# A change to a kernel

A Trainium2 kernel in Tile. Each change is traced through the code before it is run; then its result is given, and at the end why.

## The inputs

The reference program's inputs, by name, type and shape:

~~~text
L0_attn_x: float32 [8, 512, 128]
L0_attn_Wq: float32 [128, 128]
L0_attn_bq: float32 [128]
L0_attn_Wk: float32 [128, 128]
L0_attn_bk: float32 [128]
L0_attn_Wv: float32 [128, 128]
L0_attn_bv: float32 [128]
L0_attn_Wo: float32 [128, 128]
L0_attn_bo: float32 [128]
L0_ffn_keys: float32 [16, 128]
L0_ffn_w1: float32 [16, 512, 128]
L0_ffn_b1: float32 [16, 512]
L0_ffn_w2: float32 [16, 128, 512]
L0_ffn_b2: float32 [16, 128]
L0_ffn_rw: float32 [16, 128]
L0_ffn_rb: float32 [16]
L1_attn_W_Q: float32 [512, 128]
L1_attn_W_K: float32 [512, 128]
L1_attn_W_V: float32 [512, 128]
L1_attn_W_g_w: float32 [512, 128]
L1_attn_W_g_b: float32 [512]
L1_attn_W_O: float32 [128, 512]
L1_attn_decay_log: float32 [8]
L1_ffn_router_w: float32 [128, 8]
L1_ffn_router_b: float32 [8]
L1_ffn_w1: float32 [8, 128, 1024]
L1_ffn_w2: float32 [8, 512, 128]
L2_attn_W1: float32 [128, 384]
L2_attn_b1: float32 [384]
L2_attn_Wp: float32 [128, 128]
L2_attn_bp: float32 [128]
L2_ffn_W_base: float32 [128, 128]
L2_ffn_b_base: float32 [128]
L2_ffn_Wd1: float32 [8, 128, 32]
L2_ffn_bd1: float32 [8, 32]
L2_ffn_Wd2: float32 [8, 32, 128]
L2_ffn_bd2: float32 [8, 128]
L2_ffn_Wa_down: float32 [8, 128, 64]
L2_ffn_ba_down: float32 [8, 64]
L2_ffn_Wa_up: float32 [8, 64, 128]
L2_ffn_ba_up: float32 [8, 128]
L3_attn_Wq: float32 [128, 128]
L3_attn_bq: float32 [128]
L3_attn_Wk: float32 [128, 128]
L3_attn_bk: float32 [128]
L3_attn_Wv: float32 [128, 128]
L3_attn_bv: float32 [128]
L3_attn_Wp: float32 [128, 128]
L3_attn_bp: float32 [128]
L3_attn_bias_table: float32 [249, 16]
L3_attn_temperature: float32 [1]
L3_ffn_Wr: float32 [128, 8]
L3_ffn_br: float32 [8]
L3_ffn_W1: float32 [8, 128, 128]
L3_ffn_b1: float32 [8, 128]
L3_ffn_W2: float32 [8, 128, 128]
L3_ffn_b2: float32 [8, 128]
~~~

## The kernel

This version passes the check below. Parts that the changes do not touch are left out, as marked.

~~~python
import math
from contextlib import ExitStack, nullcontext
from types import SimpleNamespace
import numpy as np
import concourse.bass as bass
import concourse.tile as tile
from concourse import mybir
from concourse._compat import with_exitstack
from concourse.masks import make_identity
F32 = mybir.dt.float32
BF16 = mybir.dt.bfloat16
F32R = mybir.dt.float32r
I32 = mybir.dt.int32
U32 = mybir.dt.uint32
# ... lines 15 to 18 left out
P = 128
NB = 8
T = 512
D = 128
NI = T // P
NH = 16
HG = 4
NG = NH // HG
HD = 8
MASKED = -1.0e30
SB = 256
NEG_BIG = 1.0e6
def blk(i, n=P):
    return slice(i * n, (i + 1) * n)
@with_exitstack
def network(ctx: ExitStack, tc: tile.TileContext, io: dict):
    nc = tc.nc
    const = ctx.enter_context(tc.tile_pool(name="const", bufs=1))
# ... lines 37 to 41 left out
    small = ctx.enter_context(tc.tile_pool(name="small", bufs=2))
    wk = ctx.enter_context(tc.tile_pool(name="wk", bufs=2))
    ps = ctx.enter_context(tc.tile_pool(name="ps", bufs=2, space=PSUM))
    def ps_pair(name):
        return ps.tile([P, 2, T], F32, tag="pair", name=name, bufs=3)
    def ps_acc(name):
        return ps.tile([P, T], F32, tag="one", name=name)
    def ps_mm(name):
        return ps.tile([P, T], F32, tag="one", name=name)
# ... lines 51 to 53 left out
    for b in range(NB):
        xb = const.tile([P, NI, D], F32, tag=f"x{b}", name=f"x{b}")
        nc.sync.dma_start(xb, io["x"][b].rearrange("(i p) d -> p i d", p=P))
        x.append(xb)
    xnT = [const.tile([D, T], F32, tag=f"xnT{b}", name=f"xnT{b}") for b in range(NB)]
    def load_attention(L):
        w = {}
        w["qk"] = aw.tile([D, 2, P], F32, tag="qk", name=f"qk{L}")
        nc.sync.dma_start(w["qk"], io[f"a{L}_qk"])
        w["bqk"] = aw.tile([P, 2], F32, tag="bqk", name=f"bqk{L}")
        nc.sync.dma_start(w["bqk"], io[f"a{L}_bqk"])
        w["vo"] = aw.tile([D, 2, D], F32, tag="vo", name=f"vo{L}")
        nc.sync.dma_start(w["vo"], io[f"a{L}_vo"])
        w["bv"] = aw.tile([P, D], F32, tag="bv", name=f"bv{L}")
        nc.sync.dma_start(w["bv"], bcast_rows(io[f"a{L}_bvo"], D))
        w["bo"] = aw.tile([P, D], F32, tag="bo", name=f"bo{L}")
        nc.sync.dma_start(w["bo"], bcast_rows(io[f"a{L}_bvo"], D, D))
        return w
    att_w = {0: load_attention(0)}
    ident = const.tile([P, P], F32, name="ident")
    make_identity(nc, ident)
    ident_bf = const.tile([P, P], BF16, name="ident_bf")
    make_identity(nc, ident_bf)
    ones = const.tile([P, P], F32, name="ones")
    nc.gpsimd.memset(ones, 1.0)
    mask_qk = const.tile([P, P], BF16, name="mask_qk")
    nc.gpsimd.memset(mask_qk, 0.0)
    nc.gpsimd.affine_select(
        mask_qk, mask_qk, pattern=[[-1, P]], compare_op=ALU.is_ge, fill=MASKED, base=0, channel_multiplier=1
# ... lines 83 to 95 stand in the diff
    pick32 = wk.tile([P, NG, P], F32, tag="oT", name="pick32")
    nc.gpsimd.memset(pick32, 0.0)
    for j in range(HG):
        for r in range(2):
            nc.gpsimd.affine_select(
                pick32, pick32, pattern=[[-2, NG], [0, P]], compare_op=ALU.not_equal, fill=1.0,
                base=-32 * j - r, channel_multiplier=1,
            )
    nc.gpsimd.tensor_copy(pick, pick32)
    def norm(L, b):
        st = small.tile([P, NI, 6], F32, tag="st", name=f"st{L}_{b}")
        mv = small.tile([P, NI, 2], F32, tag="mv", name=f"mv{L}_{b}")
        for i in range(NI):
# ... lines 109 to 120 stand in the diff
                xn[:, i, :], x[b][:, i, :], mv[:, i, 0:1], rt[:, i : i + 1], ALU.subtract, ALU.mult
            )
        return xn
    def turn_norm(L, b, xn):
        pt = ps_mm(f"xt{L}_{b}")
        for i in range(NI):
            nc.tensor.transpose(pt[:, blk(i)], xn[:, i, :], ident)
        nc.scalar.copy(xnT[b], pt)
    def add_transposed(b, dT, name):
        pt = ps_mm(name)
# ... lines 131 to 137 stand in the diff
        nc.vector.tensor_tensor(eq, lg, mx.unsqueeze(2).to_broadcast([P, n, 8]), ALU.is_equal)
        at = small.tile([P, n, 8], F32, tag=f"fm_at{n}", name=f"at_{name}")
# ... lines 140 to 146 stand in the diff
        st = {}
        if vpad is None:
            vpad = []
            for k in range(2):
                v = vd.tile([P, NI, NH, 32], F32, tag="vd", name=f"vpad{L}_{k}")
                nc.gpsimd.memset(v, 0.0)
                nc.gpsimd.memset(v[:, :, :, HD : HD + 1], 1.0)
                vpad.append(v)
        def project(b, s):
# ... lines 156 to 158 left out
            nc.tensor.matmul(pp, lhsT=w["qk"][:, s, :], rhs=xnT[b], start=True, stop=True)
            high = hl.tile([P, T], F32R, tag="high", name=f"high{n}")
            nc.scalar.activation(high, pp, AF.Identity, bias=w["bqk"][:, s : s + 1])
            low = hl.tile([P, T], F32R, tag="low", name=f"low{n}")
            nc.vector.scalar_tensor_tensor(
                low, pp, w["bqk"][:, s : s + 1], high.bitcast(F32), ALU.add, ALU.subtract
            )
            apart = dram.tile([NH, 4, HD, T], F32, tag=f"apart_{name}", name=f"apart{n}")
            for r, part in enumerate(order):
                nc.sync.dma_start(apart[:, r], (high, low)[part].bitcast(F32))
            st[b][name] = apart
        def values(b):
            v = vpad[b % 2]
            pv = ps_mm(f"v{L}_{b}")
            for j in range(NI):
                nc.tensor.matmul(pv[:, blk(j)], lhsT=xnT[b][:, blk(j)], rhs=w["vo"][:, 0, :], start=True, stop=True)
            nc.vector.tensor_tensor(
# ... lines 176 to 178 left out
                ALU.add,
            )
            nc.gpsimd.tensor_tensor(x[b], x[b], w["bo"].unsqueeze(1).to_broadcast([P, NI, D]), ALU.add)
        def behind(b, i):
            v = vpad[b % 2]
            if i == 0:
                st[b]["suf"] = wk.tile([P, NI, NH, HD + 1], F32, tag="suf", name=f"suf{L}_{b}")
# ... lines 186 to 286 left out
        def second_rest(b, g, j, pr):
# ... lines 288 to 305 left out
            if causal:
                nc.gpsimd.affine_select(
                    p[:, :, 0:P], p[:, :, 0:P], pattern=[[0, 2], [1, P]], compare_op=ALU.is_ge, fill=0.0,
                    base=0, channel_multiplier=-1,
# ... lines 310 to 325 left out
        def finish(b, g):
            n = f"{L}_{b}_{g}"
            o = st.pop((b, g))
            oT = wk.tile([P, T], F32, tag="oT", name=f"oT{n}")
            nc.scalar.copy(oT, o)
            st[b, g] = oT
        def divide(b, g):
# ... lines 333 to 335 left out
            for i in range(NI):
                nc.tensor.transpose(pt[:, blk(i)], oT[:, blk(i)], ident)
            ov = pt.rearrange("p (i h c) -> p i h c", i=NI, c=32)[:, :, :, 0 : HD + 1]
            if soft is not None:
                add = small.tile([P, NI, HG, HD + 1], F32, tag="add", name=f"add{n}")
                nc.vector.tensor_tensor(
                    add,
                    st[b]["suf"][:, :, blk(g, HG), :],
                    st[b]["eq"][:, :, g, :].unsqueeze(3).to_broadcast([P, NI, HG, HD + 1]),
                    ALU.mult,
                )
                tot = small.tile([P, NI, HG, HD + 1], F32, tag="tot", name=f"tot{n}")
                nc.vector.tensor_tensor(tot, ov, add, ALU.add)
                ov = tot
            rc = small.tile([P, NI, HG], F32, tag="rc", name=f"rc{n}")
            nc.vector.reciprocal(rc, ov[:, :, :, HD])
            nc.vector.tensor_tensor(
                st[b]["out"][:, :, blk(g, 32)].rearrange("p i (h c) -> p i h c", c=HD),
                ov[:, :, :, 0:HD],
                rc.unsqueeze(3).to_broadcast([P, NI, HG, HD]),
                ALU.mult,
            )
        def end(b):
            pt = ps_mm(f"att{L}_{b}")
            for i in range(NI):
                nc.tensor.transpose(pt[:, blk(i)], st[b]["out"][:, i, :], ident)
            st[b]["aT"] = wk.tile([D, T], F32, tag="aT", name=f"aT{L}_{b}", bufs=3)
            nc.scalar.copy(st[b]["aT"], pt)
        def add(b):
            aT = st[b]["aT"]
            po = ps_mm(f"po{L}_{b}")
            for i in range(NI):
                nc.tensor.matmul(po[:, blk(i)], lhsT=aT[:, blk(i)], rhs=w["vo"][:, 1, :], start=True, stop=True)
            nc.vector.tensor_tensor(x[b], x[b], po.rearrange("p (i d) -> p i d", i=NI), ALU.add)
        def begin(b, normed=False):
            st[b] = {"out": wk.tile([P, NI, D], F32, tag="at", name=f"at{L}_{b}", bufs=2)}
            st[b]["m"] = small.tile([P, NI, NG, HG], F32, tag="max", name=f"max{L}_{b}", bufs=3)
            if not normed:
                st[b]["xn"] = norm(L, b)
        def normed_turned(b):
            turn_norm(L, b, st[b].pop("xn"))
        return SimpleNamespace(**{k: v for k, v in locals().items() if callable(v) or k in ("L", "st", "vpad")})
    AHEAD = 5
    def usual(at, A, start, soft, norms=True):
# ... lines 380 to 386 stand in the diff
                at(u - 8, 7, A.project, b, 1)
                at(u - 4, 3, A.values, b)
                if soft:
                    for i in range(NI):
                        at(u - 3, 3 + i, A.behind, b, i)
            if start + b >= 1:
                at(u - 1, 0, A.maxima, b)
                at(u - 1, 5, A.turn_maxima, b)
            for g in range(NG):
                at(u + g + 1, 1, A.finish, b, g)
                at(u + g + 1, 2, A.divide, b, g)
            at(u + 4, 5, A.end, b)
            at(u + 4, 7, A.add, b)
    def run(layers, tasks, soft, normed=None):
        units = [(A, b, g) for A in layers for b in range(NB) for g in range(NG)]
        todo = {}
        def at(u, h, f, *args):
            todo.setdefault((u + h // 8, h % 8), []).append((f, args))
        for k, A in enumerate(layers):
            usual(at, A, k * NB * NG, soft[k], normed is None)
        tasks(at)
        A = layers[0]
        def now(u, h):
            for f, args in todo.pop((u, h), []):
                f(*args)
        with tc.manual_schedule(engines={mybir.EngineType.PE}):
            for b in range(2):
                A.begin(b)
                turn_norm(A.L, b, A.st[b]["xn"])
                if normed is not None:
                    normed(b, A.st[b]["xn"])
                for s in range(2):
                    A.project(b, s)
                if b == 0:
                    for g in range(NG):
                        A.load(0, g)
            for u in range(AHEAD):
                _, b, g = units[u]
                for h in range(8):
                    A.first(b, g, h // 2, h % 2)
                    A.first_rest(b, g, h // 2, h % 2)
                    if u == 1 and h == 0:
                        A.values(0)
                    if u == 1 and h == 4:
                        A.values(1)
                    if soft[0] and u in (2, 3) and h >= 4:
                        A.behind(u - 2, h - 4)
                    now(u - AHEAD, h)
                if u < 2:
                    A.load(1, u)
            A.maxima(0)
            A.turn_maxima(0)
            for u, (A, b, g) in enumerate(units):
# ... lines 440 to 443 left out
                for h in range(8):
                    if F:
                        F.first(fb, fg, h // 2, h % 2)
                    A.second(b, g, h // 2, 1 - h % 2)
                    if F:
                        F.first_rest(fb, fg, h // 2, h % 2)
                    A.second_rest(b, g, h // 2, 1 - h % 2)
                    if h >= 2:
                        A.weigh(b, g, h // 2 - 1, h % 2)
# ... lines 453 to 456 left out
            for h in range(2):
                A.weigh(b, g, NI - 1, h)
# ... lines 459 to 463 left out
    def experts(L, pool, E, K, logits, weigh_top, weights, hidden, out, store=False):
        NC = NB * NI
        NBLK = (NB * T * K + E * (SB - 1)) // SB
        xs_d = dram.tile([NBLK * SB, D], F32, tag=f"xs{L}", name=f"xs_d{L}", bufs=1)
        ys_d = dram.tile([NBLK * SB, D], F32, tag=f"ys{L}", name=f"ys_d{L}", bufs=1)
        ids = pool.tile([P, NC, K], F32, name=f"ids{L}", bufs=1)
        gates = pool.tile([P, NC, K], F32, name=f"gates{L}", bufs=1)
        rank = pool.tile([P, NC, E], F32, name=f"rank{L}", bufs=1)
        seen = pool.tile([P, 2, E], F32, name=f"seen{L}", bufs=1)
# ... lines 473 to 478 stand in the diff
        n = NBLK * SB * D // P
        flat = xs_d.rearrange("(p n) d -> p (n d)", p=P)
        for a in range(0, n, 2 * T):
            c = min(2 * T, n - a)
            nc.sync.dma_start(flat[:, a : a + c], zero.rearrange("p k t -> p (k t)")[:, :c])
        nc.gpsimd.memset(seen[:, 0], 0.0)
        def chosen(b):
            oh = pool.tile([P, NI, K, E], F32, tag="oh", name=f"oh{L}_{b}_{len(state)}", bufs=2)
            nc.vector.tensor_tensor(
                oh,
                iota[:, 0:E].unsqueeze(1).unsqueeze(1).to_broadcast([P, NI, K, E]),
                ids[:, blk(b, NI)].unsqueeze(3).to_broadcast([P, NI, K, E]),
                ALU.is_equal,
            )
# ... lines 493 to 500 stand in the diff
            nc.vector.tensor_copy(ids[:, blk(b, NI)], where[:, :, 0:K])
            weigh_top(b, lg, top, gates[:, blk(b, NI)])
            oh = chosen(b)
            if K == 1:
                state["oh", b] = oh.rearrange("p i k e -> p (i k) e")
            else:
                m = pool.tile([P, NI, E], F32, tag="m", name=f"m{L}_{b}", bufs=2)
                nc.vector.tensor_reduce(m, oh.rearrange("p i k e -> p i e k"), AX.X, ALU.add)
                state["oh", b] = m
        def count(b):
            m = state.pop(("oh", b)).rearrange("p i e -> p (i e)")
            pc = ps_mm(f"count{L}_{b}")
            n = NI * E
            nc.tensor.matmul(pc[:, :n], lhsT=earlier, rhs=m, start=True, stop=True)
            nc.tensor.matmul(pc[:, n : 2 * n], lhsT=ones, rhs=m, start=True, stop=True)
            for i in range(NI):
                c = b * NI + i
                nc.vector.tensor_tensor(rank[:, c], pc[:, i * E : (i + 1) * E], seen[:, c % 2], ALU.add)
                nc.vector.tensor_tensor(
                    seen[:, (c + 1) % 2], pc[:, n + i * E : n + (i + 1) * E], seen[:, c % 2], ALU.add
                )
        def plan():
# ... lines 523 to 542 stand in the diff
                nc.vector.tensor_tensor(
                    past, upto[:, 1:].unsqueeze(1).to_broadcast([P, c, E]),
                    iota[:, a : a + c].unsqueeze(2).to_broadcast([P, c, E]), ALU.is_le,
                )
                nc.vector.tensor_reduce(own[:, a : a + c], past, AX.X, ALU.add)
# ... lines 548 to 559 stand in the diff
            nc.sync.dma_start(xr, normed[b].rearrange("(i p) d -> p i d", p=P))
            state["xr", b] = xr
        def scatter(b, i):
            for k in range(K):
                ins = nc.gpsimd.indirect_dma_start(
                    out=xs_d, out_offset=bass.IndirectOffsetOnAxis(ap=slots[:, b * NI + i, k : k + 1], axis=0),
                    in_=state["xr", b][:, i, :], in_offset=None, bounds_check=NBLK * SB - 1, oob_is_err=False,
                ).ins
                tc.declare_no_dep(ins, group=f"scatter{L}", reason="distinct rows")
                tc.add_to_no_dep_group(f"scatter{L}", ins)
        def fetch(j):
            wt = pool.tile([P, weights.shape[2]], F32, tag="wt", name=f"wt{L}_{j}", bufs=2)
            with tc.issue_after(state["last"]) if j else nullcontext():
                e = nc.sync.value_load(owner[0:1, j : j + 1], min_val=0, max_val=E - 1)
                state["last"] = nc.sync.dma_start(wt, weights[bass.ds(e, 1)].rearrange("e p n -> p (e n)")).ins
            xs = pool.tile([P, 2, D], F32, tag="xs", name=f"xs{L}_{j}", bufs=2)
            nc.sync.dma_start(xs, xs_d[blk(j, SB)].rearrange("(k p) d -> p k d", p=P))
            state["wt", j], state["xs", j] = wt, xs
        def turn(j):
            xs = state.pop(("xs", j))
            pt = ps_mm(f"xst{L}_{j}")
            for k in range(2):
                nc.tensor.transpose(pt[:, blk(k)], xs[:, k, :], ident)
# ... lines 583 to 585 left out
        def inner(j):
            state["h", j] = hidden(j, state["wt", j], state.pop(("xsT", j)))
        def outer(j):
            wt, h = state.pop(("wt", j)), state.pop(("h", j))
            py = ps_mm(f"y{L}_{j}")
            for k in range(2):
                for f in range(4):
                    nc.tensor.matmul(
                        py[:, blk(k)], lhsT=h[:, f, blk(k)], rhs=out(wt)[:, f, :], start=(f == 0), stop=(f == 3)
                    )
            y = pool.tile([P, 2, D], F32, tag="y", name=f"y{L}_{j}", bufs=2)
            state["bias"](wt, y, py[:, :SB].rearrange("p (k d) -> p k d", k=2))
            nc.sync.dma_start(ys_d[blk(j, SB)].rearrange("(k p) d -> p k d", p=P), y)
        def gather(b, i):
            yk = pool.tile([P, K, D], F32, tag="yk", name=f"yk{L}_{b}_{i}", bufs=2)
            for k in range(K):
                nc.gpsimd.indirect_dma_start(
                    out=yk[:, k, :], out_offset=None, in_=ys_d,
                    in_offset=bass.IndirectOffsetOnAxis(ap=slots[:, b * NI + i, k : k + 1], axis=0),
                    bounds_check=NBLK * SB - 1, oob_is_err=False,
                )
            for k in range(K):
                nc.vector.scalar_tensor_tensor(
                    x[b][:, i, :], yk[:, k, :], gates[:, b * NI + i, k : k + 1], x[b][:, i, :], ALU.mult, ALU.add
                )
        return dict(
            route=route, count=count, plan=plan, place=place, scatter=scatter, fetch=fetch, turn=turn, inner=inner,
            outer=outer, gather=gather, blocks=NBLK, state=state,
        )
    kr = const.tile([D, 2, 16], F32, name="kr")
    nc.sync.dma_start(kr, io["f0_kr"])
    lb0 = const.tile([P, 16], F32, name="lb0")
    nc.sync.dma_start(lb0, bcast_rows(io["f0_rb"], 16))
    att_w[2] = load_attention(2)
    rw1 = const.tile([D, 8], F32, name="rw1")
    nc.sync.dma_start(rw1, io["f1_rw"])
    rb1 = const.tile([P, 8], F32, name="rb1")
    nc.sync.dma_start(rb1, bcast_rows(io["f1_rb"], 8))
    w5_1 = lay.tile([P, 4 * 512 + 4 * D], F32, tag="weights", name="w5_1")
    w4_1 = w5_1[:, : 4 * 512].rearrange("p (s o) -> p s o", s=4)
    nc.sync.dma_start(w4_1, io["a1_w"])
    wo_1 = w5_1[:, 4 * 512 :].rearrange("p (k d) -> p k d", k=4)
    nc.sync.dma_start(wo_1, io["a1_wo"])
    ngb = const.tile([P, 4], F32, name="ngb")
    nc.sync.dma_start(ngb, io["a1_gb"])
    nc.vector.tensor_scalar(ngb, ngb, -1.0, None, ALU.mult)
    dec = const.tile([P, 8], F32, name="dec")
    nc.sync.dma_start(dec, bcast_rows(io["a1_decay"], 8))
    ksq = const.tile([D, 16], F32, name="ksq")
    nc.vector.tensor_tensor(ksq, kr[:, 0, :], kr[:, 0, :], ALU.mult)
    pk = ps_mm("ksq")
    nc.tensor.matmul(pk[:, :16], lhsT=ones, rhs=ksq, start=True, stop=True)
    nc.vector.tensor_tensor(lb0, lb0, pk[:, :16], ALU.subtract)
    kw = const.tile([D, 16], F32, name="kw")
    nc.vector.scalar_tensor_tensor(kw, kr[:, 0, :], 2.0, kr[:, 1, :], ALU.mult, ALU.add)
    def logits0(b):
# ... lines 642 to 654 stand in the diff
        nc.vector.tensor_reduce(sm, sh, AX.X, ALU.add)
        nc.vector.reciprocal(sm, sm)
        nc.vector.tensor_tensor(gates, sh, sm.unsqueeze(2).to_broadcast([P, NI, 4]), ALU.mult)
    m0 = tc.tile_pool(name="m0", bufs=1)
    pool0 = m0.__enter__()
    def hidden0(j, wt, xsT):
        s = ps_pair(f"h0_{j}").rearrange("p k (l t) -> p (k l) t", l=2)
        h = pool0.tile([P, 4, SB], F32, tag="h", name=f"h0_{j}", bufs=2)
        for f in range(4):
            nc.tensor.matmul(s[:, f, :], lhsT=wt[:, blk(f)], rhs=xsT, start=True, stop=True)
        for f in range(4):
            nc.scalar.activation(h[:, f, :], s[:, f, :], AF.Gelu, bias=wt[:, 8 * P + f : 8 * P + f + 1])
        return h
    def bias0(wt, y, py):
        b2 = wt[:, 8 * P + 4 : 9 * P + 4]
        nc.vector.tensor_tensor(y, py, b2.unsqueeze(1).to_broadcast([P, 2, D]), ALU.add)
    moe0 = experts(
        0, pool0, 16, 4, logits0, weigh_top0, io["f0_w"], hidden0,
        lambda wt: wt[:, 4 * P : 8 * P].rearrange("p (f d) -> p f d", f=4),
    )
    moe0["state"]["bias"] = bias0
    def more0(at):
# ... lines 677 to 679 left out
        def turn_next(b):
            xn = m["state"].pop(("xn", b))
# ... lines 682 to 694 left out
        for j in range(m["blocks"]):
# ... lines 696 to 700 left out
        t = t0 + 3 * m["blocks"] // 2 + 3
        for b in range(NB):
            for i in range(NI):
                at(0, t + b, m["gather"], b, i)
        for b in range(2):
            at(b + 2 - AHEAD, 0, m["route"], b)
            at(b + 2 - AHEAD, 4, m["count"], b)
    run([attention(0, att_w[0], True, 1.0 / math.sqrt(HD))], more0, [False], lambda b, xn: keep_normed(0, b, xn))
    m0.__exit__(None, None, None)
    m1 = tc.tile_pool(name="m1", bufs=1)
    pool1 = m1.__enter__()
    decay = pool1.tile([P, 8, T], F32, name="decay", bufs=1)
    da = const.tile([P, 8], F32, name="da")
    nc.vector.scalar_tensor_tensor(da, dec, -1.0, dec, ALU.mult, ALU.min)
    de = const.tile([P, 8], F32, name="de")
    nc.scalar.activation(de, da, AF.Exp)
    dl = const.tile([P, 8], F32, name="dl")
    nc.scalar.activation(dl, de, AF.Ln, bias=1.0)
    lng = const.tile([P, 8], F32, name="lng")
    nc.vector.scalar_tensor_tensor(lng, dec, 0.0, dl, ALU.min, ALU.subtract)
    since = wk.tile([P, T], F32, tag="aT", name="since", bufs=3)
    nc.gpsimd.iota(since, pattern=[[1, T]], base=0, channel_multiplier=-1, allow_small_or_imprecise_dtypes=True)
    nc.vector.tensor_scalar(since, since, 0.0, None, ALU.max)
    for h in range(8):
        nc.scalar.activation(decay[:, h, :], since, AF.Exp, scale=lng[:, h : h + 1])
        nc.gpsimd.affine_select(
            decay[:, h, :], decay[:, h, :], pattern=[[1, T]], compare_op=ALU.is_ge, fill=0.0, base=0,
            channel_multiplier=-1,
        )
    def logits1(b):
# ... lines 731 to 743 stand in the diff
        nc.vector.tensor_reduce(sm, sh, AX.X, ALU.add)
        nc.vector.reciprocal(gates, sm.unsqueeze(2))
    def hidden1(j, wt, xsT):
        h = pool1.tile([P, 4, SB], F32, tag="h", name=f"h1_{j}", bufs=2)
        s = []
        for k in range(2):
            s.append(ps_pair(f"h1_{j}_{k}").rearrange("p k (l t) -> p (k l) t", l=2))
            for f in range(4):
                nc.tensor.matmul(s[k][:, f, :], lhsT=wt[:, blk(4 * k + f)], rhs=xsT, start=True, stop=True)
        nc.scalar.activation(h, s[0], AF.Silu)
        nc.vector.tensor_tensor(h, h, s[1], ALU.mult)
        return h
    moe1 = experts(
        1, pool1, 8, 1, logits1, weigh_top1, io["f1_w"], hidden1,
        lambda wt: wt[:, 8 * P : 12 * P].rearrange("p (f d) -> p f d", f=4),
    )
    moe1["state"]["bias"] = lambda wt, y, py: nc.scalar.copy(y, py)
# ... lines 761 to 767 left out
    def lin_first(b, c):
        n = f"1_{b}_{c}"
        if c == 0:
            v = vd.tile([P, NI, 512], F32, tag="vd", name=f"v{n}")
            for j in range(NI):
                pv = ps_mm(f"v{n}_{j}")
                nc.tensor.matmul(pv, lhsT=xnT[b][:, blk(j)], rhs=w4_1[:, 2, :], start=True, stop=True)
# ... lines 775 to 777 left out
        for s, tag in ((0, "high"), (1, "low")):
            pq = ps_mm(f"qk{n}_{s}")
            nc.tensor.matmul(pq, lhsT=w4_1[:, s, blk(c)], rhs=xnT[b], start=True, stop=True)
# ... lines 781 to 784 left out
            nc.vector.scalar_tensor_tensor(t, pq, 0.0, lo, ALU.max, ALU.add)
            qk.append(t)
        pg = ps_mm(f"g{n}")
        nc.tensor.matmul(pg, lhsT=w4_1[:, 3, blk(c)], rhs=xnT[b], start=True, stop=True)
        eg = hl.tile([P, T], F32, tag="mT", name=f"eg{n}")
        nc.scalar.activation(eg, pg, AF.Exp, bias=ngb[:, c : c + 1], scale=-1.0)
        return qk[0], qk[1], eg
    def lin_second(b, c, qT, kT, eg):
# ... lines 793 to 796 left out
        for j in range(NI):
# ... lines 798 to 805 left out
            a = wk.tile([P, 2, T], F32, tag="p", name=f"a{n}_{j}", bufs=4)
            nc.vector.tensor_tensor(a[:, :, :width], s[:, :, :width], decay[:, 2 * c : 2 * c + 2, :width], ALU.mult)
            for k in range(2):
                r = 64 * k
                nc.tensor.matmul(
                    num[r : r + 64, q0:T],
                    lhsT=v[:, j, blk(2 * c + k, 64)],
# ... lines 813 to 824 left out
        nc.vector.tensor_scalar(dn, den, 1e-6, None, ALU.add)
        nc.vector.scalar_tensor_tensor(dn, eg, 1.0, dn, ALU.add, ALU.mult)
        nc.vector.reciprocal(dn, dn)
        nc.vector.tensor_tensor(y[c], num, dn, ALU.mult)
        if c == 3:
            po = ps_acc(f"po{n}")
            for k in range(4):
                nc.tensor.matmul(po, lhsT=wo_1[:, k, :], rhs=y[k], start=(k == 0), stop=(k == 3))
            dT = wk.tile([D, T], F32, tag="oT", name=f"dT{n}")
            nc.scalar.copy(dT, po)
# ... lines 835 to 838 left out
    for u, (b, c) in enumerate(units):
# ... lines 840 to 846 left out
        for i in range(NI):
            moe1["scatter"](b, i)
    for j in range(moe1["blocks"]):
        for step in ("fetch", "turn", "inner", "outer"):
            moe1[step](j)
    for b in range(NB):
        for i in range(NI):
            moe1["gather"](b, i)
# ... lines 855 to 861 stand in the diff
        cut[k] = f2[:, at : at + n]
# ... lines 863 to 872 stand in the diff
    nc.sync.dma_start(fb2, io["f2_b"])
    bad = const.tile([64, 8], F32, name="bad")
    nc.sync.dma_start(bad, io["f2_bad"])
    cap = const.tile([P, NI], F32, name="cap")
    nc.gpsimd.memset(cap, NEG_BIG * math.sqrt(HD))
    nc.gpsimd.affine_select(
        cap, cap, pattern=[[P, NI]], compare_op=ALU.not_equal, fill=3.0e38, base=-(T - 1), channel_multiplier=1
    )
    nbig = const.tile([P, 1], F32, name="nbig")
    nc.gpsimd.memset(nbig, -NEG_BIG)
    later = const.tile([P, P], F32, name="later")
    nc.gpsimd.memset(later, 1.0)
    nc.gpsimd.affine_select(
        later, later, pattern=[[-1, P]], compare_op=ALU.is_gt, fill=0.0, base=0, channel_multiplier=1
    )
    layer2 = attention(2, att_w[2], True, 1.0 / math.sqrt(HD), soft=(cap, nbig, later))
    def choose_of(out, w, oh, name):
        nc.vector.tensor_scalar(out, w[:, 0, :], oh[:, 0:1], None, ALU.mult)
        for e in range(1, 8):
            nc.vector.scalar_tensor_tensor(out, w[:, e, :], oh[:, e : e + 1], out, ALU.mult, ALU.add)
    def pick_column(w, oh, n, name):
        t = small.tile([n, 8], F32, tag="pc", name=f"pc_{name}")
        nc.vector.tensor_tensor(t, w, oh, ALU.mult)
        c = small.tile([n, 1], F32, tag="pcs", name=f"pcs_{name}", bufs=6)
        nc.vector.tensor_reduce(c, t, AX.X, ALU.add)
        return c
    f2s = {}
    def experts_hidden(b, k):
        if k == 0:
            f2s[b] = {"h": l3.tile([P, 2, T], F32, tag="rh", name=f"rh2_{b}")}
            f2s[b]["sq"] = small.tile([P, 8], F32, tag="sq", name=f"sq2_{b}")
        s = ps_mm(f"rh2_{b}_{k}")
        nc.tensor.matmul(s, lhsT=cut["d1"][:, blk(k)], rhs=xnT[b], start=True, stop=True)
# ... lines 906 to 917 stand in the diff
        pl = ps_mm(f"loss{n}")
# ... lines 919 to 943 stand in the diff
        f2s["d", b] = l3.tile([D, T], F32, tag="dT", name=f"dT2_{b}")
        nc.scalar.activation(f2s["d", b], po, AF.Identity, bias=bu)
    def adapter_add(b):
        add_transposed(b, f2s.pop(("d", b)), f"xd2_{b}")
    last = const.tile([P, NH], F32, name="last")
    nc.sync.dma_start(last, bcast_rows(io["a3_last"], NH))
    hk = [l3.tile([P, NH, 256], F32R, name=f"hk{k}") for k in range(2)]
    for g in range(NG):
        part = wk.tile([P, HG, 256], F32, tag="p", name=f"hk{g}", bufs=4)
        nc.sync.dma_start(part, bass.AP(io["a3_rev"].tensor, 1 + 384 * HG * g, [[1, P], [384, HG], [1, 256]]))
        nc.gpsimd.tensor_tensor(part, part, last[:, blk(g, HG)].unsqueeze(2).to_broadcast([P, HG, 256]), ALU.subtract)
        nc.gpsimd.tensor_copy(hk[0][:, blk(g, HG)], part)
        nc.gpsimd.tensor_tensor(hk[1][:, blk(g, HG)], part, hk[0][:, blk(g, HG)].bitcast(F32), ALU.subtract)
    anti32 = wk.tile([P, P], F32, tag="oT", name="anti32")
    nc.gpsimd.memset(anti32, 0.0)
    nc.gpsimd.affine_select(
        anti32, anti32, pattern=[[1, P]], compare_op=ALU.not_equal, fill=1.0, base=-(P - 1), channel_multiplier=1
    )
    anti = const.tile([P, P], F32R, name="anti")
    nc.gpsimd.tensor_copy(anti, anti32)
    rsc = const.tile([P, 1], F32, name="rsc")
    nc.sync.dma_start(rsc, bcast_rows(io["a3_temp"], 1))
    nc.vector.tensor_scalar(rsc, rsc, 0.1, 10.0, ALU.max, ALU.min)
    nc.vector.tensor_scalar(rsc, rsc, float(np.sqrt(np.float32(D))), None, ALU.mult)
    nc.vector.reciprocal(rsc, rsc)
    w3 = l3.tile([D, 2, 8, D], F32, name="w3")
    for s in range(2):
        nc.sync.dma_start(w3[:, s], io[f"f3_w{s + 1}"].rearrange("e d f -> d e f"))
    b3 = const.tile([P, 2, 8], F32, name="b3")
    nc.sync.dma_start(b3, io["f3_b"])
    wr3 = const.tile([D, 8], F32, name="wr3")
    nc.sync.dma_start(wr3, io["f3_wr"])
    br3 = const.tile([P, 8], F32, name="br3")
    nc.sync.dma_start(br3, bcast_rows(io["f3_br"], 8))
    layer3 = attention(3, att_w[3], False, rsc, bias=(anti, *hk), vpad=layer2.vpad)
    f3s = {}
    def choose(b):
        n = f"3_{b}"
        xw = small.tile([D, 8], F32, tag="xw", name=f"xw{n}")
        nc.vector.tensor_scalar(xw, wr3, xnT[b][:, 0:1], None, ALU.mult)
        pc = ps_mm(f"sc{n}")
        nc.tensor.matmul(pc[:, :8], lhsT=ones, rhs=xw, start=True, stop=True)
        sc = small.tile([P, 1, 8], F32, tag="sc", name=f"sc{n}")
        nc.vector.tensor_tensor(sc[:, 0, :], pc[:, :8], br3, ALU.add)
        oh0, _ = first_max(sc, 1, f"a{n}")
# ... lines 989 to 1020 stand in the diff
        nc.sync.dma_start(io["out"][b].rearrange("(i p) d -> p i d", p=P), x[b])
# ... lines 1022 to 1042 stand in the diff
    return {
        f"a{L}_qk": np.stack([wq, wk], 1),
        f"a{L}_bqk": np.stack([bq, bk], 1),
        f"a{L}_vo": np.stack([wv, wo], 1),
        f"a{L}_bvo": np.stack([bv, bo]),
    }
def layouts(i):
    a = {"x": i["L0_attn_x"]}
    q = {k[8:]: v for k, v in i.items() if k.startswith("L0_attn_")}
# ... lines 1052 to 1054 left out
    c = q["b1"].reshape(NH, 3, HD)
    ws = [w[:, :, s].reshape(D, D) for s in range(3)]
    cs = [c[:, s].reshape(D) for s in range(3)]
    a |= attention_layout(2, ws[0], cs[0], ws[1], cs[1], ws[2], cs[2], q["Wp"], q["bp"])
# ... lines 1059 to 1064 left out
    a["f0_w"] = np.concatenate(
        [
            q["w1"].transpose(0, 2, 1),
            q["w2"].transpose(0, 2, 1).reshape(16, 4, P, D).transpose(0, 2, 1, 3).reshape(16, P, 4 * D),
            q["b1"].reshape(16, 4, P).transpose(0, 2, 1),
            np.broadcast_to(q["b2"][:, None, :], (16, P, D)),
# ... lines 1071 to 1085 left out
    a |= {"f2_base": q["W_base"], "f2_d1": q["Wd1"], "f2_d2": q["Wd2"], "f2_ad": q["Wa_down"], "f2_au": q["Wa_up"]}
# ... lines 1087 to 1091 left out
    a |= {"f3_w1": q["W1"], "f3_w2": q["W2"], "f3_b": np.stack([q["b1"].T, q["b2"].T], 1)}
    a |= {"f3_wr": q["Wr"], "f3_br": q["br"]}
    return a
def kernel(**inputs):
# ... lines 1096 to 1098 left out
    arrays, io = {}, {}
    for name, v in layouts({k: np.asarray(v) for k, v in inputs.items()}).items():
        v = np.ascontiguousarray(v)
        arrays[f"in_{name}"] = v
        io[name] = nc.dram_tensor(f"in_{name}", v.shape, mybir.dt.from_np(v.dtype), kind="ExternalInput").ap()
    io["out"] = nc.dram_tensor("out", (NB, T, D), F32, kind="ExternalOutput").ap()
# ... lines 1105 to 1108 left out
~~~

## The check

Each version is built for the chip and then run in the instruction-level simulator with its race detector on. The run must end, and the outputs must be finite and agree with the reference within bounds. A version can fail by a data race, a semaphore race, a deadlock, NaN or inf, wrong values, a read of memory that it has not written, or a refusal by the build. The simulator fills memory that was never written with NaN and refuses most reads of bytes that still belong to an earlier tile. Tile gives a tile its slot at its first write; tiles of one tag take their slots in the order in which the code first writes them, while other ready work may be reordered; a deadlock over slots is found when the kernel is built. The race detector takes semaphore waits and drains, with what follows from them, as order. Queue order serves between TensorE's matmuls and transposes, except in the row-tile case below; on another engine it does not order a compute instruction's write after an earlier compute instruction's read, whatever the distance. It also counts as data races, when nothing orders them, two engines on one PSUM bank and 32-partition quadrant, reads included; two matmuls from different row tiles of one tiling mode into one bank and quadrant; and two Pool instructions in which different Q7 cores both read or both write the same 16 partitions, the cores being counted from each operand's start partition. A wait on an engine's compute instruction covers its earlier compute instructions. Most reads of SBUF or PSUM bytes last written under another tensor's name are refused, padding included.

## Change 1, to the kernel above

~~~diff
--- before.py
+++ after.py
@@ -83,13 +83,6 @@
     )
     iota8 = const.tile([P, 8], F32, name="iota8")
     nc.gpsimd.iota(iota8, pattern=[[1, 8]], base=-8, channel_multiplier=0, allow_small_or_imprecise_dtypes=True)
-    iota = const.tile([P, P], F32, name="iota")
-    nc.gpsimd.iota(iota, pattern=[[1, P]], base=0, channel_multiplier=0, allow_small_or_imprecise_dtypes=True)
-    earlier = const.tile([P, P], F32, name="earlier")
-    nc.gpsimd.memset(earlier, 1.0)
-    nc.gpsimd.affine_select(
-        earlier, earlier, pattern=[[1, P]], compare_op=ALU.is_gt, fill=0.0, base=0, channel_multiplier=-1
-    )
     nmx = const.tile([P, NI, P], F32, name="nmx")
     nc.gpsimd.memset(nmx, 0.0)
     pick = const.tile([P, NG, P], F32R, name="pick")
@@ -109,12 +102,8 @@
             nc.vector.bn_stats(st[:, i, :], x[b][:, i, :])
         for i in range(NI):
             nc.vector.bn_aggr(mv[:, i, :], st[:, i, :])
-        rs = small.tile([P, NI], F32, tag="rs", name=f"rs{L}_{b}")
-        nc.vector.tensor_scalar(rs, mv[:, :, 1], 1e-5, None, ALU.add)
-        ri = small.tile([P, NI], F32, tag="ri", name=f"ri{L}_{b}")
-        nc.vector.reciprocal(ri, rs)
         rt = small.tile([P, NI], F32, tag="rt", name=f"rt{L}_{b}")
-        nc.scalar.activation(rt, ri, AF.Sqrt)
+        nc.gpsimd.tensor_scalar(rt, mv[:, :, 1], 1e-5, -0.5, ALU.add, ALU.pow)
         xn = wk.tile([P, NI, D], F32, tag="aT", name=f"xn{L}_{b}", bufs=3)
         for i in range(NI):
             nc.vector.tensor_scalar(
@@ -131,7 +120,7 @@
         for i in range(NI):
             nc.tensor.transpose(pt[:, blk(i)], dT[:, blk(i)], ident)
         nc.vector.tensor_tensor(x[b], x[b], pt.rearrange("p (i d) -> p i d", i=NI), ALU.add)
-    def first_max(lg, n, name):
+    def first_max(lg, n, name, tag=""):
         mx = small.tile([P, n], F32, tag=f"fm_mx{n}", name=f"mx_{name}")
         nc.vector.tensor_reduce(mx, lg, AX.X, ALU.max)
         eq = small.tile([P, n, 8], F32, tag=f"fm_eq{n}", name=f"eq_{name}")
@@ -140,7 +129,7 @@
         nc.vector.tensor_tensor(at, eq, iota8.unsqueeze(1).to_broadcast([P, n, 8]), ALU.mult)
         mn = small.tile([P, n], F32, tag=f"fm_mn{n}", name=f"mn_{name}")
         nc.vector.tensor_reduce(mn, at, AX.X, ALU.min)
-        oh = small.tile([P, n, 8], F32, tag=f"fm_oh{n}", name=f"oh_{name}")
+        oh = small.tile([P, n, 8], F32, tag=f"fm_oh{n}{tag}", name=f"oh_{name}")
         nc.vector.tensor_tensor(oh, at, mn.unsqueeze(2).to_broadcast([P, n, 8]), ALU.is_equal)
         return oh, mx
     def attention(L, w, causal, scale, bias=None, soft=None, vpad=None):
@@ -380,7 +369,7 @@
         for b in range(NB):
             u = start + 4 * b
             if start + b >= 2:
-                at(u - 8, 0, A.begin, b, not norms)
+                at(u - 8, 0 if start == 0 else -4, A.begin, b, not norms)
                 if norms:
                     at(u - 8, 4, A.normed_turned, b)
                 at(u - 8, 6, A.project, b, 0)
@@ -473,6 +462,13 @@
         slots = pool.tile([P, NC, K], I32, name=f"slots{L}", bufs=1)
         first_slot = pool.tile([P, E], F32, name=f"first_slot{L}", bufs=1)
         owner = pool.tile([P, NBLK], I32, name=f"owner{L}", bufs=1)
+        iota = pool.tile([P, P], F32, name=f"iota{L}", bufs=1)
+        nc.gpsimd.iota(iota, pattern=[[1, P]], base=0, channel_multiplier=0, allow_small_or_imprecise_dtypes=True)
+        earlier = pool.tile([P, P], F32, name=f"earlier{L}", bufs=1)
+        nc.gpsimd.memset(earlier, 1.0)
+        nc.gpsimd.affine_select(
+            earlier, earlier, pattern=[[1, P]], compare_op=ALU.is_gt, fill=0.0, base=0, channel_multiplier=-1
+        )
         state = {}
         zero = wk.tile([P, 2, T], F32, tag="p", name=f"zero{L}", bufs=4)
         nc.gpsimd.memset(zero, 0.0)
@@ -493,8 +489,8 @@
             return oh
         def route(b):
             lg = logits(b)
-            top = small.tile([P, NI, 8], F32, tag="top", name=f"top{L}_{b}")
-            where = small.tile([P, NI, 8], U32, tag="where", name=f"where{L}_{b}")
+            top = pool.tile([P, NI, 8], F32, tag="top", name=f"top{L}_{b}", bufs=2)
+            where = pool.tile([P, NI, 8], U32, tag="where", name=f"where{L}_{b}", bufs=2)
             for i in range(NI):
                 nc.vector.max(top[:, i], lg[:, i])
                 nc.vector.max_index(where[:, i], top[:, i], lg[:, i])
@@ -523,20 +519,20 @@
             total = seen[:, NC % 2]
             most = NB * T // SB
             more = pool.tile([P, E, most], F32, tag="oh", name=f"more{L}", bufs=2)
-            edge = small.tile([P, most], F32, tag="edge", name=f"edge{L}")
+            edge = pool.tile([P, most], F32, tag="edge", name=f"edge{L}", bufs=2)
             nc.vector.tensor_scalar(edge, iota[:, 0:most], float(SB), None, ALU.mult)
             nc.vector.tensor_tensor(
                 more, total.unsqueeze(2).to_broadcast([P, E, most]),
                 edge.unsqueeze(1).to_broadcast([P, E, most]), ALU.is_gt,
             )
-            blocks = small.tile([P, E], F32, tag="blocks", name=f"blocks{L}")
+            blocks = pool.tile([P, E], F32, tag="blocks", name=f"blocks{L}", bufs=2)
             nc.vector.tensor_reduce(blocks, more, AX.X, ALU.add)
-            upto = small.tile([P, E + 1], F32, tag="upto", name=f"upto{L}")
+            upto = pool.tile([P, E + 1], F32, tag="upto", name=f"upto{L}", bufs=2)
             nc.vector.memset(upto[:, 0:1], 0.0)
             for e in range(E):
                 nc.vector.tensor_tensor(upto[:, e + 1 : e + 2], upto[:, e : e + 1], blocks[:, e : e + 1], ALU.add)
             nc.vector.tensor_scalar(first_slot, upto[:, 0:E], float(SB), None, ALU.mult)
-            own = small.tile([P, NBLK], F32, tag="own", name=f"own{L}")
+            own = pool.tile([P, NBLK], F32, tag="own", name=f"own{L}", bufs=2)
             for a in range(0, NBLK, 40):
                 c = min(40, NBLK - a)
                 past = wk.tile([P, c, E], F32, tag="p", name=f"past{L}_{a}", bufs=4)
@@ -548,12 +544,12 @@
             nc.vector.tensor_scalar(owner, own, float(E - 1), None, ALU.min)
         def place(b):
             oh = chosen(b)
-            at = small.tile([P, NI, E], F32, tag="at", name=f"at{L}_{b}")
+            at = pool.tile([P, NI, E], F32, tag="at", name=f"at{L}_{b}", bufs=2)
             nc.vector.tensor_tensor(
                 at, rank[:, blk(b, NI)], first_slot.unsqueeze(1).to_broadcast([P, NI, E]), ALU.add
             )
             nc.vector.tensor_tensor(oh, oh, at.unsqueeze(2).to_broadcast([P, NI, K, E]), ALU.mult)
-            sl = small.tile([P, NI, K], F32, tag="sl", name=f"sl{L}_{b}")
+            sl = pool.tile([P, NI, K], F32, tag="sl", name=f"sl{L}_{b}", bufs=2)
             nc.vector.tensor_reduce(sl, oh, AX.X, ALU.add)
             nc.vector.tensor_copy(slots[:, blk(b, NI)], sl)
             xr = pool.tile([P, NI, D], F32, tag="xr", name=f"xr{L}_{b}", bufs=2)
@@ -642,13 +638,13 @@
         pl = ps_mm(f"lg0_{b}")
         for i in range(NI):
             nc.tensor.matmul(pl[:, i * 16 : (i + 1) * 16], lhsT=xnT[b][:, blk(i)], rhs=kw, start=True, stop=True)
-        lg = small.tile([P, NI, 16], F32, tag="lg", name=f"lg0_{b}")
+        lg = pool0.tile([P, NI, 16], F32, tag="lg", name=f"lg0_{b}", bufs=2)
         nc.vector.tensor_tensor(
             lg, pl[:, : NI * 16].rearrange("p (i e) -> p i e", e=16), lb0.unsqueeze(1).to_broadcast([P, NI, 16]), ALU.add
         )
         return lg
     def weigh_top0(b, lg, top, gates):
-        sh = small.tile([P, NI, 4], F32, tag="sh", name=f"sh0_{b}")
+        sh = pool0.tile([P, NI, 4], F32, tag="sh", name=f"sh0_{b}", bufs=2)
         nc.vector.tensor_tensor(sh, top[:, :, 0:4], top[:, :, 0:1].to_broadcast([P, NI, 4]), ALU.subtract)
         nc.scalar.activation(sh, sh, AF.Exp)
         sm = small.tile([P, NI], F32, tag="sm", name=f"sm0_{b}")
@@ -731,13 +727,13 @@
         pl = ps_mm(f"lg1_{b}")
         for i in range(NI):
             nc.tensor.matmul(pl[:, i * 8 : (i + 1) * 8], lhsT=xnT[b][:, blk(i)], rhs=rw1, start=True, stop=True)
-        lg = small.tile([P, NI, 8], F32, tag="lg", name=f"lg1_{b}")
+        lg = pool1.tile([P, NI, 8], F32, tag="lg", name=f"lg1_{b}", bufs=2)
         nc.vector.tensor_tensor(
             lg, pl[:, : NI * 8].rearrange("p (i e) -> p i e", e=8), rb1.unsqueeze(1).to_broadcast([P, NI, 8]), ALU.add
         )
         return lg
     def weigh_top1(b, lg, top, gates):
-        sh = small.tile([P, NI, 8], F32, tag="sh", name=f"sh1_{b}")
+        sh = pool1.tile([P, NI, 8], F32, tag="sh", name=f"sh1_{b}", bufs=2)
         nc.vector.tensor_tensor(sh, lg, top[:, :, 0:1].to_broadcast([P, NI, 8]), ALU.subtract)
         nc.scalar.activation(sh, sh, AF.Exp)
         sm = small.tile([P, NI], F32, tag="sm", name=f"sm1_{b}")
@@ -855,7 +851,7 @@
     m1.__exit__(None, None, None)
     l3 = ctx.enter_context(tc.tile_pool(name="l3", bufs=1))
     att_w[3] = load_attention(3)
-    sizes = [("base", D), ("d1", 256), ("d2", 256), ("ad", 8 * 64), ("au", 8 * D)]
+    sizes = [("base", D), ("d1", 256), ("ad", 8 * 64), ("au", 8 * D)]
     f2 = lay.tile([P, sum(n for _, n in sizes)], F32, tag="weights", name="f2")
     cut, at = {}, 0
     for k, n in sizes:
@@ -863,10 +859,12 @@
         at += n
     nc.sync.dma_start(cut["base"], io["f2_base"])
     nc.sync.dma_start(cut["d1"].rearrange("p (e h) -> p e h", e=8), io["f2_d1"].rearrange("e d h -> d e h"))
-    nc.sync.dma_start(cut["d2"].rearrange("p (k d) -> p k d", k=2), io["f2_d2"].rearrange("(k e) h d -> (e h) k d", k=2))
+    d2 = l3.tile([P, 8, D], F32, name="d2")
+    nc.gpsimd.memset(d2, 0.0)
+    for e in range(8):
+        nc.sync.dma_start(d2[blk(e % 4, 32), e], io["f2_d2"][e])
     nc.sync.dma_start(cut["ad"].rearrange("p (e r) -> p e r", e=8), io["f2_ad"].rearrange("e d r -> d e r"))
     nc.sync.dma_start(cut["au"][:64].rearrange("p (e o) -> p e o", e=8), io["f2_au"].rearrange("e r o -> r e o"))
-    d2 = cut["d2"].rearrange("p (k d) -> p k d", k=2)
     ad = cut["ad"].rearrange("p (e r) -> p e r", e=8)
     au = cut["au"][:64].rearrange("p (e o) -> p e o", e=8)
     fb2 = const.tile([P, 19], F32, name="fb2")
@@ -906,12 +904,14 @@
         nc.vector.tensor_scalar(f2s[b]["h"][:, k, :], s, fb2[:, 1 + k : 2 + k], 0.0, ALU.add, ALU.max)
     def loss_of(b, e):
         n = f"2_{b}_{e}"
-        r = 32 * (e % 4)
         s = ps_mm(f"rc{n}")
-        nc.tensor.matmul(s, lhsT=d2[r : r + 32, e // 4, :], rhs=f2s[b]["h"][r : r + 32, e // 4, :], start=True, stop=True)
+        nc.tensor.matmul(s, lhsT=d2[:, e, :], rhs=f2s[b]["h"][:, e // 4, :], start=True, stop=True)
         rc = l3.tile([P, T], F32, tag="df", name=f"df{n}", bufs=2)
-        nc.scalar.activation(rc, s, AF.Identity, bias=fb2[:, 3 + e : 4 + e])
-        nc.gpsimd.tensor_tensor(rc, rc, xnT[b], ALU.subtract)
+        if e % 2:
+            nc.vector.scalar_tensor_tensor(rc, s, fb2[:, 3 + e : 4 + e], xnT[b], ALU.add, ALU.subtract)
+        else:
+            nc.scalar.activation(rc, s, AF.Identity, bias=fb2[:, 3 + e : 4 + e])
+            nc.gpsimd.tensor_tensor(rc, rc, xnT[b], ALU.subtract)
         nc.scalar.activation(rc, rc, AF.Square, accum_out=f2s[b]["sq"][:, e : e + 1])
     def best(b):
         n = f"2_{b}"
@@ -919,25 +919,29 @@
         nc.tensor.matmul(pl[:, :8], lhsT=ones, rhs=f2s[b]["sq"], start=True, stop=True)
         neg = small.tile([P, 1, 8], F32, tag="neg", name=f"neg{n}")
         nc.vector.tensor_scalar(neg[:, 0, :], pl[:, :8], -1.0 / (T * D), None, ALU.mult)
-        oh, _ = first_max(neg, 1, f"l{n}")
-        oh = oh[:, 0, :]
-        wd = wk.tile([D, 64], F32, tag="wd", name=f"wd{n}", bufs=1)
-        choose_of(wd, ad, oh, n)
-        wu = wk.tile([64, D], F32, tag="wu", name=f"wu{n}", bufs=1)
-        choose_of(wu, au, oh[:64], n)
-        bd = pick_column(bad, oh[:64], 64, f"bd{n}")
+        oh, _ = first_max(neg, 1, f"l{n}", tag="l")
+        f2s[b] = {"oh": oh[:, 0, :]}
+    def adapter_in(b):
+        n, oh = f"2_{b}", f2s[b]["oh"]
+        f2s[b]["wd"] = wk.tile([D, 64], F32, tag="wd", name=f"wd{n}", bufs=1)
+        choose_of(f2s[b]["wd"], ad, oh, n)
+        f2s[b]["bd"] = pick_column(bad, oh[:64], 64, f"bd{n}")
+    def adapter_up(b):
+        n, oh = f"2_{b}", f2s[b]["oh"]
+        f2s[b]["wu"] = wk.tile([64, D], F32, tag="wu", name=f"wu{n}", bufs=1)
+        choose_of(f2s[b]["wu"], au, oh[:64], n)
         bu = pick_column(fb2[:, 11:19], oh, P, f"bu{n}")
         nc.vector.tensor_tensor(bu, bu, fb2[:, 0:1], ALU.add)
-        f2s[b] = (wd, wu, bd, bu)
+        f2s[b]["bu"] = bu
     def adapter_hidden(b):
-        wd, _, bd, _ = f2s[b]
+        wd, bd = f2s[b]["wd"], f2s[b]["bd"]
         pa = ps_mm(f"pa2_{b}")
         nc.tensor.matmul(pa[:64, :], lhsT=wd, rhs=xnT[b], start=True, stop=True)
         a = l3.tile([P, T], F32, tag="dT", name=f"ad2_{b}")[:64]
         nc.vector.tensor_scalar(a, pa[:64, :], bd, 0.0, ALU.add, ALU.max)
         f2s["a", b] = a
     def adapter_out(b):
-        _, wu, _, bu = f2s.pop(b)
+        wu, bu = f2s[b]["wu"], f2s.pop(b)["bu"]
         po = ps_mm(f"ba2_{b}")
         nc.tensor.matmul(po, lhsT=cut["base"], rhs=xnT[b], start=True, stop=False)
         nc.tensor.matmul(po, lhsT=wu, rhs=f2s.pop(("a", b)), start=False, stop=True)
@@ -989,32 +993,28 @@
         rest = small.tile([P, 1, 8], F32, tag="rest", name=f"rest{n}")
         nc.vector.scalar_tensor_tensor(rest, oh0, -3.0e38, sc, ALU.mult, ALU.add)
         oh1, _ = first_max(rest, 1, f"b{n}")
-        got = []
-        both_w = l3.tile([D, 2, 2, D], F32, tag="ws", name=f"ws{n}")
-        for k, oh in enumerate((oh0, oh1)):
-            o = oh[:, 0, :]
-            ws = both_w[:, k]
-            for s in range(2):
-                choose_of(ws[:, s, :], w3[:, s], o, n)
-            got.append((ws, pick_column(b3[:, 0, :], o, P, f"p{n}_{k}")))
         both = small.tile([P, 8], F32, tag="both", name=f"both{n}")
         nc.vector.tensor_tensor(both, oh0[:, 0, :], oh1[:, 0, :], ALU.add)
-        f3s[b] = got, pick_column(b3[:, 1, :], both, P, f"q{n}")
+        f3s[b] = {"oh": (oh0[:, 0, :], oh1[:, 0, :]), "ws": l3.tile([D, 2, 2, D], F32, tag="ws", name=f"ws{n}")}
+        f3s[b]["b1"] = [pick_column(b3[:, 0, :], oh, P, f"p{n}_{k}") for k, oh in enumerate(f3s[b]["oh"])]
+        f3s[b]["b2"] = pick_column(b3[:, 1, :], both, P, f"q{n}")
+    def choose_weights(b, k, s):
+        choose_of(f3s[b]["ws"][:, k, s, :], w3[:, s], f3s[b]["oh"][k], f"3_{b}")
     def inner3(b, k):
         if k == 0:
             f3s["h", b] = l3.tile([P, 2, T], F32, tag="rh", name=f"h3_{b}")
-        ws, b1 = f3s[b][0][k]
         s = ps_mm(f"h3_{b}_{k}")
-        nc.tensor.matmul(s, lhsT=ws[:, 0, :], rhs=xnT[b], start=True, stop=True)
-        nc.scalar.activation(f3s["h", b][:, k, :], s, AF.Gelu, bias=b1)
+        nc.tensor.matmul(s, lhsT=f3s[b]["ws"][:, k, 0, :], rhs=xnT[b], start=True, stop=True)
+        nc.vector.tensor_scalar(f3s["h", b][:, k, :], s, f3s[b]["b1"][k], None, ALU.add)
+        if k == 1:
+            nc.scalar.activation(f3s["h", b], f3s["h", b], AF.Gelu)
     def outer3(b):
-        got, b2 = f3s.pop(b)
         h = f3s.pop(("h", b))
         po = ps_mm(f"o3_{b}")
-        for k, (ws, _) in enumerate(got):
-            nc.tensor.matmul(po, lhsT=ws[:, 1, :], rhs=h[:, k, :], start=(k == 0), stop=(k == 1))
+        for k in range(2):
+            nc.tensor.matmul(po, lhsT=f3s[b]["ws"][:, k, 1, :], rhs=h[:, k, :], start=(k == 0), stop=(k == 1))
         f3s["d", b] = l3.tile([D, T], F32, tag="df", name=f"dT3_{b}", bufs=2)
-        nc.vector.tensor_scalar(f3s["d", b], po, b2, 0.5, ALU.add, ALU.mult)
+        nc.vector.tensor_scalar(f3s["d", b], po, f3s.pop(b)["b2"], 0.5, ALU.add, ALU.mult)
     def add3(b):
         add_transposed(b, f3s.pop(("d", b)), f"xd3_{b}")
     def store(b):
@@ -1022,21 +1022,26 @@
     def more23(at):
         for b in range(NB):
             u = 4 * b
-            slots = [(2, 3), (2, 4), (2, 5), (2, 6), (2, 7), (3, 3), (3, 4), (3, 6)]
+            slots = [(2, 3), (2, 5), (2, 7), (3, 2), (3, 4), (3, 6), (4, 1), (4, 3)]
             at(u + 1, 7, experts_hidden, b, 0)
             at(u + 2, 0, experts_hidden, b, 1)
             for e, (k, h) in enumerate(slots):
                 at(u + k, h, loss_of, b, e)
-            at(u + 4, 0, best, b)
-            at(u + 5, 0, adapter_hidden, b)
-            at(u + 5, 7, adapter_out, b)
-            at(u + 6, 2, adapter_add, b)
+            at(u + 4, 6, best, b)
+            at(u + 5, 1, adapter_in, b)
+            at(u + 5, 4, adapter_up, b)
+            at(u + 5, 7, adapter_hidden, b)
+            at(u + 6, 3, adapter_out, b)
+            at(u + 6, 7, adapter_add, b)
             u += NB * NG
-            at(u - 1, 3, choose, b)
-            at(u + 1, 3, inner3, b, 0)
-            at(u + 1, 4, inner3, b, 1)
-            at(u + 1, 7, outer3, b)
-            at(u + 2, 3, add3, b)
+            at(u - 2, 3, choose, b)
+            for k in range(2):
+                for s in range(2):
+                    at(u - 2, 6 + 3 * (2 * k + s), choose_weights, b, k, s)
+            at(u, 5, inner3, b, 0)
+            at(u, 7, inner3, b, 1)
+            at(u + 1, 4, outer3, b)
+            at(u + 1, 7, add3, b)
             at(u + 4, 7, store, b)
     run([layer2, layer3], more23, [True, False])
 def attention_layout(L, wq, bq, wk, bk, wv, bv, wo, bo):
~~~

### Trace

1. Hunks in order.
 - `iota` and `earlier` leave `const`.
 - `norm` drops `rs`, `ri` and the Sqrt; Pool now writes `rt` with add, then pow.
 - `first_max` gains `tag`.
 - `A.begin` for layer 3 moves to h = -4.
 - `experts` makes `iota{L}` and `earlier{L}` in `pool`, and moves `top`, `where`, `edge`, `blocks`, `upto`, `own`, `at` and `sl` there.
 - `lg` and `sh` move to `pool0`/`pool1`.
 - `cut["d2"]` becomes `d2` [P, 8, D] in `l3`, zeroed and then filled by eight DMAs.
 - `loss_of` uses K = 128; odd e goes to the Vector engine.
 - `best` splits into `best`, `adapter_in` and `adapter_up`.
 - `choose` splits off `choose_weights`; `inner3` adds its bias on Vector and applies one Gelu to both halves.
 - `more23` has new times.

2. `iota` and `earlier`: is either read before its write or outside its scope? Printed readers are `chosen`, `count` and `plan`, all closures inside `experts`, called after its body has issued the iota, memset and affine_select. The largest index in `plan` is NBLK: (16384 + 4080)//256 = 79 for layer 0, and (4096 + 2040)//256 = 23 for layer 1, both under 128. Names carry L, so the two pools do not clash. Left-out lines cannot be checked for another reader.

3. `nc.gpsimd.tensor_scalar(rt, mv[:, :, 1], 1e-5, -0.5, ALU.add, ALU.pow)`: input [P, 4] at step 2, output [P, 4], both F32 in SBUF, so the rule against Pool in PSUM is not touched. The value is (var + eps)^-0.5, what reciprocal then sqrt gave. `mv` comes from Vector and `rt` is read by Vector; both are tiles, so waits are generated. All operands start at partition 0, so each Pool core stays with its own 16 partitions. The Trainium skill does not say whether pow is accepted on Pool; this stays a residual risk.

4. Layer 3 begin: `at` maps (u - 8, -4) to (u - 9, 4). For b = 0, u = 32, that is (23,4); the turn is at (24,4). Is x[b] final? Layer 2 writes x[b] last in `adapter_add` at (4b+6, 7): (6,7) for b = 0, and (34,7) for b = 7 against its norm at (51,4). Layer 3's own bias add in `values` is at (u-4,3) = (28,3), after the norm. Tag `aT`, three slots: xn lives (23,4) to (24,4), and layer 2's `end`/`add` tile lives (24,5) to (24,7). At most two are live.

5. `xnT[b]`: layer 3 overwrites it at (24+4b, 4). The last layer 2 reader is `adapter_out` at (4b+6, 3). Distance 18 units; closed by code order.

6. `d2` values: `d1` columns are e*32+h, so `h[:, k]` holds experts 4k to 4k+3, partition 32*(e%4)+h. The DMA fills `d2[blk(e % 4, 32), e]` from `io["f2_d2"][e]`, [32, 128] each. e = 0 has rows 0-31, e = 5 has rows 32-63 with `h[:, 1]`, and e = 7 has rows 96-127. The rest is zero from the memset, which covers the whole tile, and `h` is fully written by both `experts_hidden` calls before (u+2,3). The product equals the old 32-row one. Memset and DMA overlap within one tile, hence ordered by the tracked write-after-write.

7. Space in the last phase. `l3` grows 8*128*4 = 4096 B. The `weights` slot stays at 2560*4 = 10240 B, since `f2` was already smaller. Freed, padded to 32 B: const 1024; small, two slots each: top 256, where 256, edge 128, blocks 128, upto 192, own 640, at 512, sl 128, lg 512, sh 256, together 3008; rs and ri 128. Added: `fm_oh1l` 64. Net 4096 + 64 - 1024 - 3008 - 128 = 0. In phases 0 and 1 the same tags only change pool, with layer-sized slots. No growth results.

8. `loss_of`, odd e: `scalar_tensor_tensor(rc, s, fb2, xnT[b], ...)` has one PSUM tensor, one SBUF tensor and a [P, 1] scalar, all at partition 0. At most one PSUM input is obeyed. Result s + bias - x, as on the even path. `df` has two slots; each rc ends at its own Square.

9. `rh`, one slot. h2_b is written from (u+1,7), with its last read now at (u+4,3); the next is written at (u+5,7). At the join: h2_7 has its last read at (32,3), and `inner3(0,0)` writes at (32,5). TensorE is in manual order, so that read precedes; no cycle. h3_b ends at (u+1,4), the next at (u+4,5).

10. `ws`, one slot: `choose_weights` for b at (u-2,6), (u-1,1), (u-1,4), (u-1,7). All four parts exist before `inner3` at (u,5) and `outer3` at (u+1,4). The next first write is at (u+2,6), after the release.

11. One-hots. `fm_oh1`, two slots: oh0_b and oh1_b are read until (u-1,7), the next `choose` is at (u+2,3). Could layer 2's `best` take a slot between them? For b = 7 `best` is at (32,6), but it uses tag `fm_oh1l`. That one is read until `adapter_up` (33,4), with no later writer.

12. `pcs`, six slots, order around the join: bd6, bu6, p00, p01, q0, bd7, bu7, p10, p11, q1. bu7 at (33,4) needs bd6, freed (29,7). p10 at (34,3) needs bu6, freed (30,3). p11 needs p00, freed (32,5); q1 needs p01, freed (32,7). p21 and q2 at (38,3) need bd7, freed (33,7), and bu7, freed at (34,3). No wait points at later code.

13. `wd` and `wu`, one slot each: wd (u+5,1) to (u+5,7), wu (u+5,4) to (u+6,3); the next begin at (u+9,1) and (u+9,4). `dT`, one slot: `ad2` from (u+5,7) is read by the matmul in `adapter_out`, then `dT2` is written by the activation after it; `adapter_add` reads at (u+6,7), before the next (u+9,7).

14. PSUM tag `one`, two slots: each new `ps_mm` has one consumer, which waits on no later TensorE instruction by steps 9, 10 and 13. The bookkeeping of `o` is left out.

15. Dictionary order: `best` reads `sq` before replacing `f2s[b]`; `adapter_out` reads `wu` before the pop; `outer3` uses `ws` before popping `b2`. `inner3` writes both halves, at k = 0 and k = 1, before the joint Gelu, so bias and function are unchanged. `sq`, two slots, is finished by `best` at (u+4,6), after all eight losses.

16. Tail: the latest time is `store` at (64,7) for b = 7; `add3` is at (61,7), and `add` is appended before `store`. No task falls later than before.

17. Weighing: no fault found. The riskiest new reuse is `rh` at the join of layers, closed by `at(u, 5, inner3, b, 0)` coming after the last loss slot `(4, 3)`. Left over are Pool's acceptance of pow and the exact space balance. The forecast is a pass.

Verdict before the run: it passes the check (chance of passing: 84 in 100).

### Result

The version was refused by the build.

~~~text
AssertionError: tensor_scalar on nc.gpsimd: op0=add and op1=pow must each be one of bypass, add, subtract, mult, max, min, is_equal, is_gt, is_ge, is_le, is_lt, the Pool engine's TENSOR_SCALAR op set (neuron-cc: NCC_IXCG966 "Instruction engine check failed (Pool)"; a bit-vector op pair is a Vector-engine-only form there, NCC_IBIR766). not_equal and the bit-vector ops run on nc.vector.tensor_scalar; divide, pow, mod and abs_max on neither engine's tensor_scalar
  line 704, in network: run([attention(0, att_w[0], True, 1.0 / math.sqrt(HD))], more0, [False], lambda b, xn: keep_normed(0, b, xn))
  line 403, in run: A.begin(b)
  line 363, in begin: st[b]["xn"] = norm(L, b)
  line 106, in norm: nc.gpsimd.tensor_scalar(rt, mv[:, :, 1], 1e-5, -0.5, ALU.add, ALU.pow)
~~~

## Trying a fix

The build stops at the first call of `norm`, reached from `A.begin(b)` in `run`. Change 1 replaced add, reciprocal and Sqrt by one `nc.gpsimd.tensor_scalar` with `ALU.add` and `ALU.pow`. The message admits `add` on Pool but not `pow`, and says that no engine's `tensor_scalar` takes `pow`, so a move to Vector would not help. Steps 3 and 17 left this as a risk and forecast a pass. A repair has to supply (var + 1e-5)^-0.5 from accepted operations: add and reciprocal on Vector, then Sqrt on the Scalar engine, as the passing kernel did. Step 7 counts the 128 bytes of `rs` and `ri` as freed with a net of zero, so all three operations work in place on `rt`. No other printed line uses `pow`.

~~~diff
--- before.py
+++ after.py
@@ -104,5 +104,7 @@
             nc.vector.bn_aggr(mv[:, i, :], st[:, i, :])
         rt = small.tile([P, NI], F32, tag="rt", name=f"rt{L}_{b}")
-        nc.gpsimd.tensor_scalar(rt, mv[:, :, 1], 1e-5, -0.5, ALU.add, ALU.pow)
+        nc.vector.tensor_scalar(rt, mv[:, :, 1], 1e-5, None, ALU.add)
+        nc.vector.reciprocal(rt, rt)
+        nc.scalar.activation(rt, rt, AF.Sqrt)
         xn = wk.tile([P, NI, D], F32, tag="aT", name=f"xn{L}_{b}", bufs=3)
         for i in range(NI):
~~~

Each operation with its operand types stood in the passing kernel, and `sm` and `sh` already show reciprocal and activation in place. Tile orders the three accesses to `rt`, and its two slots stay, so the space of the failing version does not grow. The arithmetic equals the old one. The risk left is a second fault that the early stop hid: the exact space balance, a left-out reader of `iota` or `earlier`, or the new times in `more23`. Chance of passing: 85 in 100.

The patched version passed the check.

The run confirms that the build accepts the restored route and that the whole check passes; the patched version was not run on a chip. The patch cures the fault. It gives up the norm without a Sqrt and keeps the change's other parts, including the removal of `rs` and `ri`. "all three operations work in place on `rt`" is wrong: the add reads `mv`, and only the reciprocal and Sqrt are in place.

## Why change 1 failed

The rule that decides is the builder's, stated in its message: Pool's `tensor_scalar` takes a fixed set of ops, and a power is outside it on Pool and Vector alike. Before the change, these lines stayed within the accepted forms: an add and a reciprocal on Vector, then an `AF.Sqrt` activation. The Trainium skill's ScalarE page advises that order, VectorE's reciprocal followed by a Sqrt, for an inverse square root.

On a chip. The build refuses this version, so no program exists and nothing reaches a chip.

The trace in hindsight. Step 3 is where the forecast failed. It looked at the right line, left the acceptance of pow on Pool as "a residual risk", and step 17 still said "no fault found"; the verdict after it gave 84 in 100. It tested memory, partitions and waits, but not the set of ops. The printed kernel gave a warning: its own form used three instructions for this value, every printed `tensor_scalar` of it uses add, subtract, mult, max or min, and `ALU.pow` appears nowhere in its printed code. That is a hint, not the rule.

Step 7 counts `rs` and `ri` as freed and reports a net change of exactly 0. The patched version leaves that count standing, because it reuses `rt` and adds no tag. Its build shows that the layout fits. How near the limit the space is cannot be told from what is printed.

Step 16 ends with "No task falls later than before", which is false against the diff. `best` moves from (u+4,0) to (u+4,6), `adapter_add` from (u+6,2) to (u+6,7), and the choice of weights from (u-1,3) to as late as (u-1,7). This has no part in the refusal, and the patched version passes with these times.

To carry over. When a change moves a `tensor_scalar` to another engine or gives it another ALU op, check each op against the set that the builder accepts for that engine; pow is outside it on Pool and on Vector. An op new to the kernel whose legality stays open should weigh heavily in the forecast.
